# A change to a kernel

A Trainium2 kernel in raw Bass. Each change is traced through the code before it is run; then its result is given, and at the end why.

## The inputs

From the reference program:

~~~python
kernel_name = 'mk_gnn_resnorm_d4_gnn_r32_247f32'
~~~

The reference program's inputs, by name, type and shape:

~~~text
x: float32 [3125, 256]
src: int32 [50000]
dst: int32 [50000]
edge_type_3: int32 [50000]
node_type_4: int32 [3125]
L0_gnn_Wl0: float32 [256, 128]
L0_gnn_Wr0: float32 [256, 128]
L0_gnn_att0: float32 [2, 64]
L0_gnn_b0: float32 [128]
L0_gnn_Wl1: float32 [128, 256]
L0_gnn_Wr1: float32 [128, 256]
L0_gnn_att1: float32 [2, 128]
L0_gnn_b1: float32 [256]
L1_gnn_W: float32 [256, 256]
L1_gnn_attn_l: float32 [1, 8, 32]
L1_gnn_attn_r: float32 [1, 8, 32]
L2_gnn_W_Q: float32 [3, 4, 8, 32, 32]
L2_gnn_W_K: float32 [3, 4, 8, 32, 32]
L2_gnn_W_V: float32 [3, 4, 8, 32, 32]
L2_gnn_W_E: float32 [3, 3, 8, 32, 32]
L2_gnn_mu: float32 [3, 8, 3]
L2_gnn_Wo: float32 [3, 256, 256]
L2_gnn_bo: float32 [3, 256]
L2_gnn_ln1_g: float32 [3, 256]
L2_gnn_ln1_b: float32 [3, 256]
L2_gnn_ln2_g: float32 [3, 256]
L2_gnn_ln2_b: float32 [3, 256]
L2_gnn_w1: float32 [3, 256, 1024]
L2_gnn_b1: float32 [3, 1024]
L2_gnn_w2: float32 [3, 1024, 256]
L2_gnn_b2: float32 [3, 256]
L2_gnn_out_g: float32 [256]
L2_gnn_out_b: float32 [256]
L3_gnn_W1: float32 [256, 1024]
L3_gnn_b1: float32 [1024]
L3_gnn_gamma: float32 [1024]
L3_gnn_beta: float32 [1024]
L3_gnn_W2: float32 [1024, 256]
L3_gnn_b2: float32 [256]
~~~

## The kernel

This version passes the check below. Parts that the changes do not touch are left out, as marked.

~~~python
from contextlib import ExitStack
import concourse.bass as bass
from concourse import mybir
F32 = mybir.dt.float32
I32 = mybir.dt.int32
BF16 = mybir.dt.bfloat16
ALU = mybir.AluOpType
ACT = mybir.ActivationFunctionType
AX = mybir.AxisListType.X
RMAX = bass.bass_isa.ReduceOp.max
P = 128
N, D, E = 3125, 256, 50000
# ... lines 13 to 15 left out
GT = 2
GRP = (E + N + NT * (GT * P - 1)) // (GT * P)
BT = 16
BG = BT // GT
NB = -(-GRP // BG)
T = NB * BT
# ... lines 22 to 29 left out
assert (P - 1) * EC < E and NB % 2 == 1 and NT % 2 == 1 and GRP <= NB * BG
class Signal:
    def __init__(self, handle):
        self.sem, self.base = handle, 0
    def at(self, n):
        return self.base + n
def ds(start, n):
    return bass.ds(start, n)
def needed(n):
    return not isinstance(n, int) or n > 0
def gnn_kernel(nc, A, out):
    ctx = ExitStack()
    with ctx:
        def sb(name, shape, dt=F32):
            return ctx.enter_context(nc.sbuf_tensor(name, shape, dt))
# ... lines 45 to 53 left out
        seg_dram = dram("seg_dram", (1, T * P + 2))
        hid_dram = dram("hid_dram", (8, P, NP))
        ident = sb("ident", [P, P])
        ones = sb("ones", [P, P])
        iota_row = sb("iota_row", [P, P])
        lane_mask = sb("lane_mask", [P, 16])
        same_head = sb("same_head", [P, P])
        head_col = sb("head_col", [P, H])
        slot_src = sb("slot_src", [P, T], I32)
        slot_typed = sb("slot_typed", [P, T], I32)
# ... lines 64 to 70 stand in the diff
        X = sb("X", [P, NT, D])
        acc = sb("acc", [P, NT, 272])
        arena = sb("arena", [P, 24640])
        QTAB = 2 * BT * 512
        qtab = arena[:, QTAB:QTAB + NT * D].rearrange("p (j c) -> p j c", j=NT)
        small = sb("small", [P, 256])
        PS = [ctx.enter_context(nc.psum_tensor(f"bank{i}", [P, 512], F32)) for i in range(8)]
        loaded = sig("loaded")
        step = sig("step")
        made = sig("made")
# ... lines 81 to 83 left out
        def constants():
# ... lines 85 to 90 left out
            with nc.Block() as block:
# ... lines 92 to 96 left out
                def _(dve):
                    n = 0
                    def link(op):
                        nonlocal n
                        n += 1
                        op.then_inc(step.sem, 1)
                        dve.wait_ge(step.sem, step.at(n))
# ... lines 104 to 107 left out
                    link(dve.tensor_scalar(ident[:, :], iota_row[:, :], pf[:, 0:1], None, ALU.is_equal))
# ... lines 109 to 112 left out
                    link(dve.tensor_scalar(lane_mask[:, :], iota_row[:, 0:16], pf[:, 1:2], None, ALU.is_equal))
                    link(dve.tensor_scalar(head_col[:, :], iota_row[:, 0:H], pf[:, 2:3], None, ALU.is_equal))
                    link(dve.tensor_scalar(w, ii, 4, None, ALU.logical_shift_right))
                    link(dve.tensor_copy(cf, w))
                    link(dve.tensor_scalar(same_head[:, :], cf, pf[:, 2:3], None, ALU.is_equal))
# ... lines 118 to 131 left out
        seg_lane = arena[:, 17024:17024 + NB * (P + 2)].rearrange("p (b s) -> p b s", b=NB)
# ... lines 133 to 139 left out
        group_f = view(V2 + 32, GRP)
        block_f = view(V2 + 32 + GRP, GRP)
        pads = acc[:, :, :].rearrange("p a b -> p (a b)")[:, 0:T * 8].rearrange("p (t f) -> p t f", f=8)
        assert W0 + V2 + 32 + 2 * GRP <= 13312
# ... lines 144 to 150 left out
        before = arena[:, R0 + 3584:R0 + 4096].bitcast(BF16).rearrange("p (a u c) -> p a u c", a=2, u=QC)
# ... lines 152 to 211 left out
        def histogram():
            with nc.Block() as block:
                @block.vector
                def _(dve):
                    n = 0
                    def link(op):
                        nonlocal n
                        n += 1
                        op.then_inc(step.sem, 1)
                        dve.wait_ge(step.sem, step.at(n))
# ... lines 222 to 225 left out
                    def body(i, first=False):
                        for q in range(RING):
                            if not first:
                                dve.wait_ge(counted.sem, counted.at(RING * i + q - RING + 1))
                            for u in range(QC):
                                for oh, number in ((oh_hi, hi), (oh_lo, lo)):
                                    op = dve.tensor_scalar(oh[:, q, u, :], iota_row[:, 0:LH],
                                                           number[:, ds(QC * (RING * i + q) + u, 1)], None,
                                                           ALU.is_equal)
                            op.then_inc(onehot.sem, 1)
                            if isinstance(i, int) and RING * i + q == NQ - 1:
# ... lines 237 to 243 left out
                def _(pe):
                    def body(i):
                        for q in range(RING):
                            first, last = [isinstance(i, int) and RING * i + q == x for x in (0, NQ - 1)]
# ... lines 248 to 260 left out
        def place_nodes():
# ... lines 262 to 264 left out
            with nc.Block() as block:
                @block.vector
                def _(dve):
                    n = 0
                    def link(op):
                        nonlocal n
                        n += 1
                        op.then_inc(step.sem, 1)
                        dve.wait_ge(step.sem, step.at(n))
                    link(dve.tensor_tensor(small[:, 128:256], ident[:, :], iota_row[:, :], ALU.mult))
# ... lines 275 to 285 left out
                    link(dve.tensor_scalar(m_pair, chalf, pcol[:, 1:2], None, ALU.is_equal))
# ... lines 287 to 296 left out
                    link(dve.tensor_scalar(q[:, 3:4], PS[1][0:LH, 0:1], float(GT * P - 1), None, ALU.add))
                    link(dve.tensor_copy(it[:, 0:1], q[:, 3:4]))
                    link(dve.tensor_scalar(it[:, 1:2], it[:, 0:1], (GT * P).bit_length() - 1, None,
# ... lines 300 to 305 left out
                    link(dve.tensor_scalar(q[:, 6:7], q[:, 5:6], float(GT * P), q[:, 8:9], ALU.mult, ALU.add))
# ... lines 307 to 314 left out
                    link(dve.tensor_scalar(block_f[0:LH, :], group_f[0:LH, :], q[:, 5:6], q[:, 7:8],
# ... lines 316 to 318 left out
                    link(dve.tensor_scalar(block_f, PS[4][:, 0:GRP], -1.0, None, ALU.add))
                    link(dve.memset(block_of[:, :, :], 0))
                    for k in range(2):
                        link(dve.tensor_copy(block_of[0:1, k, 2 * k:2 * k + GRP], block_f[0:1, :]))
                    marks["step"] = n
                @block.gpsimd
                def _(pool):
                    pool.iota(group_f, pattern=[[1, GRP]], base=0, channel_multiplier=0,
                              allow_small_or_imprecise_dtypes=True).then_inc(made.sem, 1)
                @block.tensor
                def _(pe):
# ... lines 330 to 336 left out
                    pe.matmul(PS[4][:, 0:GRP], ones[0:LH, :], block_f[0:LH, :], start=True, stop=True)\
# ... lines 338 to 356 left out
        def make_records():
            def build(dve, link):
# ... lines 359 to 387 left out
                link(dve.tensor_copy(ident_b, ident[:, :]))
            vector_phase(build)
        def sort_edges():
            LAG = dict(one_hots=0, turn=1, place=2, pair=2, mask=3, rank=4, pick=5)
# ... lines 392 to 406 left out
            class Quad:
                def __init__(self, i, w, lag):
                    self.q = RING * i + w - lag
                    self.r, self.a = (w - lag) % RING, (w - lag) % 2
                    self.there = not isinstance(i, int) or 0 <= self.q < NQ
                    self.batch_column = self.r // 4 % 2, self.r % 4 * QC
                    self.batch = 2 * i + (w - lag) // 4
            with nc.Block() as block:
                @block.vector
                def _(dve):
                    linked = 0
                    def slot_fn(i, w):
                        x = Quad(i, w, LAG["one_hots"])
                        if x.there:
                            if needed(x.q - RING + 1):
                                dve.wait_ge(picked_up.sem, picked_up.at(x.q - RING + 1))
                            for u in range(QC):
                                for oh, number in ((oh_hi, hi), (oh_lo, lo)):
                                    op = dve.tensor_scalar(oh[:, x.r, u, :], iota_row[:, 0:LH],
                                                           number[:, ds(QC * x.q + u, 1)], None, ALU.is_equal)
                            op.then_inc(onehot.sem, 1)
                        x = Quad(i, w, LAG["pick"])
                        if x.there:
# ... lines 430 to 434 left out
                        x = Quad(i, w, LAG["place"])
                        if x.there:
# ... lines 437 to 445 left out
                        x = Quad(i, w, LAG["pick"])
                        if x.there:
# ... lines 448 to 451 left out
                        x = Quad(i, w, LAG["mask"])
                        if x.there:
# ... lines 454 to 460 left out
                        if x.r % 4 == 0 and x.there:
                            a = x.batch_column[0]
                            cols = min(SC, EC - SC * x.batch) if isinstance(i, int) else SC
                            n = 0
                            def link(op):
                                nonlocal n
                                n += 1
                                op.then_inc(step.sem, 1)
                                dve.wait_ge(step.sem, step.at(5 * x.batch + n))
# ... lines 470 to 476 left out
                            link(dve.tensor_tensor(pf[:, 2, :], pf[:, 0, :], nowhere[:, ds(SC * x.batch, cols)],
                                                   ALU.add))
                            uses = (x.batch - a) // 2 if isinstance(i, int) else i + (w - SCATTER) // 4 // 2
# ... lines 480 to 483 left out
                            link(dve.tensor_copy(stage_rec[:, a, 0:cols, :], rec[:, ds(SC * x.batch, cols), :]))
# ... lines 485 to 487 left out
                def _(pe):
                    def slot_fn(i, w):
                        x = Quad(i, w, LAG["turn"])
                        if x.there:
# ... lines 492 to 504 left out
                        x = Quad(i, w, LAG["rank"])
                        if x.there:
# ... lines 507 to 517 left out
                        x = Quad(i, w, LAG["pair"])
                        if x.there:
# ... lines 520 to 528 left out
                def _(act):
                    def slot_fn(i, w):
                        x = Quad(i, w, LAG["turn"])
                        if x.there:
# ... lines 533 to 535 left out
                            act.activation(hiT_b[:, x.a, :, :], turned_hi[x.a].rearrange(four, u=QC), ACT.Copy)\
# ... lines 537 to 539 left out
                            act.activation(hiT[:, x.a, :, :], turned_hi[x.a].rearrange(four, u=QC), ACT.Copy)\
# ... lines 541 to 579 left out
        def load_slots():
            q4 = T // 4
            segT = arena[0:q4, 0:4 * P].rearrange("p (q s) -> p q s", q=4)
            with nc.Block() as block:
# ... lines 584 to 608 left out
                def _(pe):
                    pe.wait_ge(loaded.sem, loaded.at(16))
                    for q in range(4):
                        pe.transpose(PS[0][0:q4, q * P:q * P + P], slots[:, q * q4:(q + 1) * q4, 2], ident[:, :])\
# ... lines 613 to 617 left out
        def find_borders():
            ends = arena[0:1, 0:2 * T].rearrange("p (k t) -> p k t", k=2)
            tb = tile_border[:, :].rearrange("p (b c) -> p b c", c=33)
# ... lines 621 to 624 left out
            with nc.Block() as block:
                @block.sync
                def _(sp):
                    seg = seg_dram.tensor
                    for h in range(H):
                        sp.dma_start(seg_lane[16 * h:16 * h + 16, :, :],
                                     bass.AP(tensor=seg, offset=0, ap=[[P, 16], [BT * P, NB], [1, P + 2]]))\
# ... lines 632 to 644 left out
                def _(dve):
                    n = 0
                    def link(op):
                        nonlocal n
                        n += 1
                        op.then_inc(step.sem, 1)
                        dve.wait_ge(step.sem, step.at(n))
# ... lines 652 to 656 left out
                    dif = differs[:, 0:NB * (P + 1)].rearrange("p (b s) -> p b s", b=NB)
                    link(dve.tensor_tensor(dif, seg_lane[:, :, 1:P + 2], seg_lane[:, :, 0:P + 1], ALU.not_equal))
                    link(dve.tensor_scalar(border[:, :], differs[:, 0:NB * (P + 1)], -BIG, None, ALU.mult))
                    dve.wait_ge(multiplied.sem, multiplied.at(2))
                    across = [P, NB, BT]
                    link(dve.tensor_tensor(tb[:, :, 0:16], last_of, firsts.unsqueeze(2).to_broadcast(across),
                                           ALU.not_equal))
                    link(dve.tensor_tensor(tb[:, :, 0:16], tb[:, :, 0:16], late.unsqueeze(1).to_broadcast(across),
                                           ALU.max))
                    link(dve.tensor_tensor(tb[:, :, 17:33], first_of, lasts.unsqueeze(2).to_broadcast(across),
                                           ALU.not_equal))
                    link(dve.tensor_tensor(tb[:, :, 17:33], tb[:, :, 17:33], early.unsqueeze(1).to_broadcast(across),
                                           ALU.max))
                    link(dve.memset(tb[:, 0:1, 16:17], 1.0))
# ... lines 671 to 676 stand in the diff
                    link(dve.tensor_scalar(loc, loc, small[:, 0:1], None, ALU.is_equal))
                    link(dve.tensor_copy(differs[:, 64:64 + NB], last_of[:, :, BT - 1]))
                    link(dve.memset(same, 0.0))
                    link(dve.tensor_tensor(same[:, 1:NB], first_of[:, 1:NB, 0], differs[:, 64:64 + NB - 1],
                                           ALU.is_equal))
                    link(dve.tensor_tensor(straddle[:, :], loc, same, ALU.mult))
                    marks["step"] = n
            loaded.base += 160
            multiplied.base += 2
            step.base += marks["step"]
        rows_sb = arena[:, 0:QTAB].rearrange("p (a t c) -> p a t c", a=2, t=BT)
        TAIL = QTAB + NT * D
        weighted = arena[:, TAIL:TAIL + 4 * 272].rearrange("p (a t c) -> p a t c", a=2, t=GT)
        seg_a, seg_b, shifted, powers, final_max, logits = [arena[:, TAIL + 1088 + P * i:TAIL + 1088 + P * i + P]
                                                    for i in range(6)]
        onehots = sb("onehots", [P, 2, BT, P])
        spreads = sb("spreads", [P, 2, GT * P])
        raw = sb("raw", [P, 2, BT * H])
        bars = sb("bars", [P, P + 1])
        seg_max = sb("seg_max", [P, 2, P])
        spread_cols = sb("spread_cols", [P, 33])
        carried = sb("carried", [P, 33])
        carry = sb("carry", [P, 4])
        head_rhs = sb("head_rhs", [P, H])
        rescale = sb("rescale", [P, 2 * H])
        att = sb("att", [P, 2 * D])
        names = ("oh_made", "oh_turned", "spread_made", "target_spread", "activated", "leaked", "multiplied_rows", "raw_made",
                 "logits_made", "logits_turned", "mid", "cols_made", "cols_spread", "shifted_made", "powers_made",
                 "powers_turned", "powers_kept", "scale_rhs", "scale_spread", "scale_in", "scale_made", "weighted_made",
                 "denominator_made", "summed", "added_up", "distance", "rescaled")
        S = {n: sig(n) for n in names}
        arrived = [[sig(f"arrived{a}{k}") for k in range(BG)] for a in range(2)]
        def edge_pass(kind, table, width):
            gin, gatv2, gat, hgt = (kind == k for k in ("gin", "gatv2", "gat", "hgt"))
            cw = {"gatv2": width, "gat": H, "hgt": D, "gin": 0}[kind]
            C = width // H if gatv2 else D // H
            v0 = D if hgt else 0
            wc = D if gin else H * (C + (2 if gat else 1))
            loc = slot_loc
            index = slot_typed if hgt else slot_src
            pot = [PS[0][:, 0:GT * P], PS[1][:, 0:GT * P]]
            z = [PS[2][:, :].rearrange("p (t c) -> p t c", t=GT), PS[3][:, :].rearrange("p (t c) -> p t c", t=GT)]
            sums = [PS[4][:, 0:wc], PS[5][:, 0:wc]]
            plt, pcols, pscale = PS[6][:, 0:P], PS[6][:, P:P + 33], PS[6][:, 192:192 + H]
# ... lines 721 to 726 stand in the diff
                if needed(x.g - 2 * BG + 1):
                    dve.wait_ge(S["summed"].sem, S["summed"].at(x.g - 2 * BG + 1))
                for t in (GT * x.k, GT * x.k + 1):
                    op = dve.tensor_scalar(onehots[:, x.a, t, :], iota_row[:, :], loc[:, ds(BT * x.batch + t, 1)],
                                           None, ALU.is_equal)
                op.then_inc(S["oh_made"].sem, 1)
            def one_hots_act(act, x):
                if needed(x.g - 2 * BG + 1):
                    act.wait_ge(S["summed"].sem, S["summed"].at(x.g - 2 * BG + 1))
                for t in (GT * x.k, GT * x.k + 1):
                    act.activation(onehots[:, x.a, t, :], iota_row[:, :], ACT.Abs, scale=-1.0,
                                   bias=loc[:, ds(BT * x.batch + t, 1)]).then_inc(S["distance"].sem, 1)
                act.wait_ge(S["distance"].sem, S["distance"].at(2 * x.g + 2))
                both = onehots[:, x.a, GT * x.k:GT * x.k + GT, :]
                act.activation(both, both, ACT.Relu, scale=-1.0, bias=1.0).then_inc(S["oh_made"].sem, 1)
            def lane_split(ap, c):
                return ap.rearrange("p t (h c) -> p t h c", c=c)
            def next_blocks(engine, shifted_by, col, n=BG):
                return nc.values_load_multi_w_load_instructions(
                    block_of[0:1, shifted_by, ds(col, n)], engines=[engine], min_val=0, max_val=NT - 1,
                    skip_runtime_bounds_check_because="place_nodes counts blocks: the values are 0 to NT - 1")[1]
            class Group:
                def __init__(self, i, w, lag):
                    ahead, self.k = (w - lag) // BG, (w - lag) % BG
                    self.a = ahead % 2
                    self.batch, self.use = 2 * i + ahead, i + (ahead - self.a) // 2
                    self.g = 2 * BG * i + w - lag
                    self.there = not isinstance(i, int) or 0 <= self.g < NB * BG
            def at_batch(i, w, lag):
                x = Group(i, w, lag)
                return x if x.there and x.k == 0 else None
            LAG = dict(one_hots=0, turn=1, target=2, logit=3, weigh=14, add_up=15, keep=16)
            if gin:
                LAG.update(add_up=7, keep=8)
            LOGITS, TURN_LOGITS, IN_TILE, ACROSS, POWERS = 10, 11, 11, 12, 13
            FULL = NB * BG // (2 * BG)
            SLOTS = NB * BG + LAG["keep"]
            G16 = 2 * BG
            with nc.Block() as block:
                def slots(eng, slot_fn):
                    for i in range(2):
                        for w in range(G16):
                            slot_fn(i, w)
                    with eng.Fori(2, FULL) as i:
                        for w in range(G16):
                            slot_fn(i, w)
                    for q in range(FULL * G16, SLOTS):
                        slot_fn(q // G16, q % G16)
                def batches(eng, batch_fn):
                    batch_fn(0, 0, 0)
                    batch_fn(1, 1, 0)
                    with eng.Fori(1, (NB - 1) // 2) as i:
                        batch_fn(2 * i, 0, i)
                        batch_fn(2 * i + 1, 1, i)
                    batch_fn(NB - 1, 0, (NB - 1) // 2)
                @block.gpsimd
                def _(pool):
                    freed = S["summed"] if gin else S["weighted_made"]
                    for g in range(NB * BG):
                        s, k = g // BG, g % BG
# ... lines 787 to 790 left out
                        if needed(BG * (s - 2) + k + 1):
                            pool.wait_ge(freed.sem, freed.at(BG * (s - 2) + k + 1))
                            pool.sem_inc(tick.sem, 1)
                            if not gin:
                                pool.wait_ge(S["raw_made"].sem, S["raw_made"].at(BG * (s - 2) + k + 1))
                                pool.sem_inc(tick.sem, 1)
                        for t in (GT * k, GT * k + 1):
# ... lines 798 to 803 left out
                def _(pe):
                    block_no = None
                    def slot_fn(i, w):
                        nonlocal block_no
                        x = at_batch(i, w, TURN_LOGITS)
                        if x and not gin:
# ... lines 810 to 812 left out
                            pe.transpose(plt, logits[:, :], ident[:, :]).then_inc(S["logits_turned"].sem, 1)
                        x = Group(i, w, LAG["turn"])
                        if x.there and not gin:
# ... lines 816 to 818 left out
                            pe.transpose(pot[x.k % 2][:, 0:P], onehots[:, x.a, GT * x.k, :], ident[:, :])
                            pe.transpose(pot[x.k % 2][:, P:2 * P], onehots[:, x.a, GT * x.k + 1, :], ident[:, :])\
                              .then_inc(S["oh_turned"].sem, 1)
                        if w == 0 and not gin and not (isinstance(i, int) and G16 * i >= NB * BG + 2):
                            block_no = next_blocks(mybir.EngineType.PE, 1, G16 * i, G16)
                        x = Group(i, w, LAG["target"])
                        if x.there and not gin:
# ... lines 826 to 830 left out
                            for t in range(GT):
                                mm = pe.matmul(z[x.k % 2][:, t, 0:cw], spreads[:, x.k % 2, t * P:t * P + P],
                                               qtab[:, block_no[w], 0:cw], start=True, stop=not gatv2)
                                if gatv2:
                                    mm = pe.matmul(z[x.k % 2][:, t, 0:cw], ident[:, :],
                                                   rows_sb[:, x.a, GT * x.k + t, 0:cw], start=False, stop=True)
                            mm.then_inc(S["target_spread"].sem, 1)
                        x = at_batch(i, w, ACROSS)
                        if x and not gin:
# ... lines 840 to 843 left out
                        if x and not gin:
# ... lines 845 to 851 left out
                            else:
                                if needed(BG * x.batch):
                                    pe.wait_ge(S["weighted_made"].sem, S["weighted_made"].at(BG * x.batch))
                            if gat:
                                pe.transpose(PS[7][:, P:2 * P], final_max[:, :], ident[:, :])
                            pe.transpose(PS[7][:, 0:P], powers[:, :], ident[:, :])\
                              .then_inc(S["powers_turned"].sem, 1)
                        x = Group(i, w, LAG["add_up"])
                        if x.there:
                            if gin:
                                pe.wait_ge(S["oh_made"].sem, S["oh_made"].at(x.g + 1))
                                pe.wait_ge(arrived[x.a][x.k].sem, arrived[x.a][x.k].at(32 * (x.use + 1)))
                            else:
                                pe.wait_ge(S["weighted_made"].sem, S["weighted_made"].at(x.g + 1))
                                pe.wait_ge(S["denominator_made"].sem, S["denominator_made"].at(x.g + 1))
                            if needed(x.g - 1):
                                pe.wait_ge(S["added_up"].sem, S["added_up"].at(x.g - 1))
# ... lines 869 to 880 stand in the diff
                            if needed(x.g - 1):
                                act.wait_ge(S["target_spread"].sem, S["target_spread"].at(x.g - 1))
                            act.activation(spreads[:, x.k % 2, :], pot[x.k % 2], ACT.Copy)\
                               .then_inc(S["spread_made"].sem, 1)
                        x = Group(i, w, LAG["target"])
                        if x.there and gatv2:
                            act.wait_ge(S["target_spread"].sem, S["target_spread"].at(x.g + 1))
                            act.activation(rows_sb[:, x.a, GT * x.k:GT * x.k + GT, D:D + cw], z[x.k % 2][:, :, 0:cw],
                                           ACT.Copy, scale=0.2)\
                               .then_inc(S["activated"].sem, 1)
                        x = Group(i, w, LAG["one_hots"])
                        if x.there and not oh_dve:
# ... lines 893 to 899 left out
                        x = at_batch(i, w, LAG["weigh"])
                        if x:
                            act.wait_ge(S["powers_turned"].sem, S["powers_turned"].at(x.batch + 1))
                            if needed(BG * x.batch):
                                act.wait_ge(S["denominator_made"].sem, S["denominator_made"].at(BG * x.batch))
                            act.activation(stats[:, 0:(2 if gat else 1) * P], PS[7][:, 0:(2 if gat else 1) * P],
                                           ACT.Copy).then_inc(S["powers_kept"].sem, 1)
                            act.wait_ge(S["powers_kept"].sem, S["powers_kept"].at(x.batch + 1))
                        x = Group(i, w, LAG["weigh"])
                        if x.there:
                            if needed(x.g - 1):
                                act.wait_ge(S["summed"].sem, S["summed"].at(x.g - 1))
                            wt = lane_split(weighted[:, x.k % 2, :, 0:wc], wc // H)
                            if gat:
                                act.activation(wt[:, :, :, C + 1],
                                               max_sb[:, :, GT * x.k:GT * x.k + GT].rearrange("p h t -> p t h"),
                                               ACT.Copy).then_inc(kept.sem, 1)
                            if gatv2:
                                act.wait_ge(arrived[x.a][x.k].sem, arrived[x.a][x.k].at(32 * (x.use + 1)))
                                for t in range(GT):
                                    for h in range(2):
                                        lanes = slice(h * H // 2, (h + 1) * H // 2)
                                        op = act.activation(
                                            wt[:, t, lanes, 0:C],
                                            rows_sb[:, x.a, GT * x.k + t, h * cw // 2:(h + 1) * cw // 2]
                                            .rearrange("p (r c) -> p r c", r=H // 2),
                                            ACT.Copy, scale=powers_sb[:, h * H // 2, GT * x.k + t:GT * x.k + t + 1])
                                op.then_inc(S["weighted_made"].sem, 1)
                            act.activation(wt[:, :, :, C],
                                           powers_sb[:, :, GT * x.k:GT * x.k + GT].rearrange("p h t -> p t h"),
                                           ACT.Copy).then_inc(S["denominator_made"].sem, 1)
                        x = at_batch(i, w, LAG["weigh"])
                        if x:
                            act.wait_ge(S["scale_in"].sem, S["scale_in"].at(x.batch + 1))
                            if needed(x.batch):
                                act.wait_ge(S["rescaled"].sem, S["rescaled"].at(x.batch))
                            act.activation(rescale[:, H:2 * H], rescale[:, 0:H], ACT.Exp)\
                               .then_inc(S["scale_made"].sem, 1)
                    if not gin:
                        slots(act, slot_fn)
                @block.vector
# ... lines 941 to 946 stand in the diff
                        dve.wait_ge(S["powers_kept"].sem, S["powers_kept"].at(x.batch + 1))
                        if needed(x.g - 1):
                            dve.wait_ge(S["summed"].sem, S["summed"].at(x.g - 1))
                        wt = lane_split(weighted[:, x.k % 2, :, 0:wc], wc // H)
                        src = rows_sb[:, x.a, GT * x.k:GT * x.k + GT, v0:v0 + H * C]
                        p = pat[:, :, GT * x.k:GT * x.k + GT].rearrange("p h t -> p t h")
                        dve.tensor_tensor(wt[:, :, :, 0:C], lane_split(src, C),
                                          p.unsqueeze(3).to_broadcast([P, GT, H, C]), ALU.mult)\
                           .then_inc(S["weighted_made"].sem, 1)
                    def slot_fn(i, w):
                        nonlocal block_no
                        linked = 0
                        x = Group(i, w, LAG["one_hots"])
                        if x.there and oh_dve:
                            one_hots(dve, x)
                        xl = Group(i, w, LAG["logit"])
                        pr = z[xl.k % 2][:, :, 0:cw]
                        src = rows_sb[:, xl.a, GT * xl.k:GT * xl.k + GT, :]
                        if xl.there and gatv2:
                            dve.wait_ge(S["activated"].sem, S["activated"].at(xl.g + 1))
                            dve.tensor_tensor(pr, pr, src[:, :, D:D + cw], ALU.max).then_inc(S["leaked"].sem, 1)
                        elif xl.there and not gin:
                            dve.wait_ge(S["target_spread"].sem, S["target_spread"].at(xl.g + 1))
                            dve.wait_ge(arrived[xl.a][xl.k].sem, arrived[xl.a][xl.k].at(32 * (xl.use + 1)))
                        if xl.there and hgt:
                            dve.tensor_tensor(pr, pr, src[:, :, 0:D], ALU.mult).then_inc(S["multiplied_rows"].sem, 1)
                        xw = Group(i, w, LAG["weigh"])
                        if xw.there and w_dve and xw.k > 0:
                            weigh(xw)
                        def link(op):
                            nonlocal linked
                            linked += 1
                            op.then_inc(S["mid"].sem, 1)
                            dve.wait_ge(S["mid"].sem, S["mid"].at(MID * x.batch + linked))
                        x = at_batch(i, w, IN_TILE)
                        if x and not gin:
# ... lines 983 to 995 left out
                        if x and not gin:
                            linked = 3
                            dve.wait_ge(S["cols_spread"].sem, S["cols_spread"].at(x.batch + 1))
                            link(dve.tensor_tensor(carried[:, :], pcols, tile_border[:, ds(33 * x.batch, 33)],
# ... lines 1000 to 1016 left out
                        r = r[:, GT * xl.k:GT * xl.k + GT, :]
                        if xl.there and gatv2:
                            dve.wait_ge(S["leaked"].sem, S["leaked"].at(xl.g + 1))
                            for t in range(GT):
                                for h in range(2):
                                    ch = slice(cw // 2 * h, cw // 2 * h + cw // 2)
                                    op = dve.tensor_tensor_reduce(
                                        out=z[xl.k % 2][:, t, ch], in0=z[xl.k % 2][:, t, ch], in1=att[:, ch],
                                        scale=1.0, scalar=0.0, op0=ALU.mult, op1=ALU.add,
                                        accum_out=r[:, t, h:h + 1])
                            op.then_inc(S["raw_made"].sem, 1)
                        elif xl.there and gat:
                            dve.tensor_tensor(r, pr, src[:, :, D:D + H], ALU.add).then_inc(S["raw_made"].sem, 1)
# ... lines 1030 to 1042 stand in the diff
                                                  av.rearrange("p (h c) -> p h c", h=H),
# ... lines 1044 to 1049 stand in the diff
                            weigh(xw)
                        x = at_batch(i, w, ACROSS)
                        if x and not gin:
                            linked = 7
                            link(dve.tensor_scalar(carry[:, 2:3], seg_max[:, x.a, 0:1], lane_mask[:, 0:1], None,
                                                   ALU.mult))
                            link(dve.scalar_tensor_tensor(carry[:, 3:4], seg_max[:, 1 - x.a, P - 1:P],
                                                          lane_mask[:, 15:16], carry[:, 2:3], ALU.mult,
                                                          ALU.subtract))
                            if needed(x.batch):
                                dve.wait_ge(S["scale_spread"].sem, S["scale_spread"].at(x.batch))
# ... lines 1061 to 1063 left out
                        if x and not gin:
# ... lines 1065 to 1067 left out
                            dve.tensor_scalar(rescale[:, 0:H], pscale, straddle[:, ds(x.batch, 1)], None, ALU.mult)\
                               .then_inc(S["scale_in"].sem, 1)
                        x = at_batch(i, w, LOGITS)
                        if x and not gin:
                            if needed(BG * x.batch + BG):
                                dve.wait_ge(S["raw_made"].sem, S["raw_made"].at(BG * x.batch + BG))
# ... lines 1074 to 1080 left out
                            else:
# ... lines 1082 to 1084 left out
                                else:
                                    op = dve.tensor_tensor(out_l, r, slot_bar[:, ds(BT * x.batch, BT)].unsqueeze(1)
# ... lines 1087 to 1090 left out
                            dve.tensor_copy(bars[:, :], border[:, ds((P + 1) * x.batch, P + 1)])\
# ... lines 1092 to 1095 left out
            G = NB * BG
            per_group = ("oh_made", "summed", "added_up")
            if not gin:
                per_group += ("oh_turned", "spread_made", "target_spread", "raw_made", "weighted_made",
                              "denominator_made")
                for n in ("logits_made", "logits_turned", "cols_made", "cols_spread", "shifted_made", "powers_made",
                          "rescaled", "powers_turned", "powers_kept", "scale_rhs", "scale_spread", "scale_in", "scale_made"):
                    S[n].base += NB
                S["mid"].base += NB * 9
            if gatv2:
                per_group += ("activated", "leaked")
            if hgt:
                per_group += ("multiplied_rows",)
            if gat or hgt:
# ... lines 1110 to 1114 left out
            for a in range(2):
                for k in range(BG):
                    arrived[a][k].base += 32 * ((NB + 1 - a) // 2)
# ... lines 1118 to 1121 left out
        vecs = sb("vecs", [P, 4 * D])
        cols = sb("cols", [P, 32])
        stats = sb("stats", [P, 256])
        ln = sb("ln", [P, 6 * NT])
# ... lines 1126 to 1130 left out
        def sweep(eng, *stages):
            def one(s, a):
                for k, f in enumerate(stages):
                    if f is not None and not (isinstance(s, int) and not 0 <= s - k < NT):
# ... lines 1135 to 1156 left out
        def vector_phase(f):
            with nc.Block() as block:
                @block.vector
                def _(dve):
                    n = 0
                    def link(op):
                        nonlocal n
                        n += 1
                        op.then_inc(step.sem, 1)
                        dve.wait_ge(step.sem, step.at(n))
# ... lines 1167 to 1215 left out
        def project(src, kb, rhs, n, act_out=None, dve_out=None, dve_ops=1, table=None, width=0, bias=None):
# ... lines 1217 to 1219 left out
            with nc.Block() as block:
# ... lines 1221 to 1246 left out
                def _(pe):
                    def turn(j, a):
# ... lines 1249 to 1251 left out
                        for k in range(kb):
                            op = pe.transpose(turned[a][:, k * P:k * P + P], xin[:, a, k * P:k * P + P], ident[:, :])
# ... lines 1254 to 1268 left out
                def _(act):
                    def turn(j, a):
# ... lines 1271 to 1273 left out
                        act.activation(xT[:, a, 0:kb * P], turned[a], ACT.Copy).then_inc(D_["turned_sb"].sem, 1)
# ... lines 1275 to 1280 left out
                if table is not None:
                    @block.sync
                    def _(sp):
                        def store(j, a):
# ... lines 1285 to 1291 left out
                            sp.dma_start(table[ds(P * j, P), :], stage[:, a, 0:width]).then_inc(stored[a].sem, 16)
# ... lines 1293 to 1309 left out
        def normalised(lanes, C, denominator):
            def f(dve, link):
                av = acc[:, :, 0:H * lanes].rearrange("p j (h c) -> p j h c", h=H)
                inv = stats[:, 0:NT * H].rearrange("p (j h) -> p j h", j=NT)
                denominator(dve, link, av, inv)
                hv = hbuf[:, :, 0:H * C].rearrange("p j (h c) -> p j h c", h=H)
                for h in range(H):
                    op = dve.tensor_tensor(hv[:, :, h, :], av[:, :, h, 0:C],
# ... lines 1318 to 1320 left out
        def layer_0():
            w = arena[:, 0:4096].rearrange("p (k n) -> p k n", k=2)
            load(*[(w[:, k, 0:128], A["L0_gnn_Wl0"][k * P:k * P + P, :]) for k in range(2)],
                 *[(w[:, k, 128:256], A["L0_gnn_Wr0"][k * P:k * P + P, :]) for k in range(2)],
                 (w[:, 0, 256:512], A["L0_gnn_Wl1"][:, :]), (w[:, 0, 512:768], A["L0_gnn_Wr1"][:, :]),
                 (att[:, 0:128], row(A["L0_gnn_att0"].rearrange("h c -> (h c)"))),
                 (att[:, 256:512], row(A["L0_gnn_att1"].rearrange("h c -> (h c)"))),
                 (vecs[:, 0:128], row(A["L0_gnn_b0"])), (vecs[:, 256:512], row(A["L0_gnn_b1"])))
            project(lambda j: X[:, j, :], 2, w[:, :, 0:256], 256,
                    act_out=lambda act, j, a, ps: act.activation(stage[:, a, 0:128], ps[:, 0:128], ACT.Copy),
# ... lines 1331 to 1333 left out
            def denominator(C):
                def f(dve, link, av, inv):
                    link(dve.tensor_scalar(inv, av[:, :, :, C], 1e-30, None, ALU.max))
                    link(dve.reciprocal(inv, inv))
                return f
            def relu(dve, link):
# ... lines 1340 to 1343 left out
                link(dve.tensor_copy(att[:, 0:256], att[:, 256:512]))
            vector_phase(relu)
            load((w[:, 0, 256:512], A["L0_gnn_Wl1"][:, :]), (w[:, 0, 512:768], A["L0_gnn_Wr1"][:, :]))
            project(lambda j: hbuf[:, j, 0:128], 1, w[:, :, 256:768], 512,
                    act_out=lambda act, j, a, ps: act.activation(stage[:, a, 0:256], ps[:, 0:256], ACT.Copy),
# ... lines 1349 to 1357 left out
        def layer_1():
            w_in = arena[:, 0:512].rearrange("p (o n) -> p o n", o=2)
            w = arena[:, 512:1024].rearrange("p (k n) -> p k n", k=2)
            load(*[(w_in[:, o, :], A["L1_gnn_W"][o * P:o * P + P, :]) for o in range(2)],
                 (att[:, 0:256], row(A["L1_gnn_attn_l"].rearrange("a h c -> (a h c)"))),
                 (att[:, 256:512], row(A["L1_gnn_attn_r"].rearrange("a h c -> (a h c)"))))
            with nc.Block() as block:
                @block.tensor
                def _(pe):
                    for k in range(2):
                        for o in range(2):
                            pe.transpose(PS[0][:, k * D + o * P:k * D + o * P + P], w_in[:, o, k * P:k * P + P],
                                         ident[:, :]).then_inc(multiplied.sem, 1)
# ... lines 1371 to 1376 left out
            def logit_parts(dve, j, a, ps):
                for k, out_ in ((0, stage[:, a, D:D + H]), (1, qtab[:, j, 0:H])):
                    if needed(2 * j + k):
                        dve.wait_ge(D_["dve_out"].sem, D_["dve_out"].at(2 * j + k))
                    dve.tensor_tensor(tmp[:, 0, :], ps, att[:, k * D:k * D + D], ALU.mult).then_inc(D_["tmp"].sem, 1)
# ... lines 1382 to 1385 left out
            project(lambda j: X[:, j, :], 2, w, 256,
                    act_out=lambda act, j, a, ps: act.activation(stage[:, a, 0:256], ps, ACT.Copy),
# ... lines 1388 to 1390 left out
            av = acc[:, :, 0:H * 34].rearrange("p j (h c) -> p j h c", h=H)
# ... lines 1392 to 1394 left out
            def maxima(dve, link):
                link(dve.tensor_copy(top, av[:, :, :, 33]))
# ... lines 1397 to 1408 left out
            def denominator(dve, link, av, inv):
                link(dve.tensor_tensor(inv, av[:, :, :, 32], factor, ALU.mult))
# ... lines 1411 to 1419 left out
        def typed_tables(l):
# ... lines 1421 to 1429 left out
            def prepare(dve, link):
                link(dve.memset(arena[:, 1792:2560], 0.0))
                for t in range(4):
                    link(dve.tensor_scalar(is_type[:, t, :], type_of[:, :], float(t), None, ALU.is_equal))
# ... lines 1434 to 1447 left out
            with nc.Block() as block:
                @block.tensor
                def _(pe):
                    for k in range(2):
                        pe.transpose(PS[0][:, k * P:k * P + P], w_k[:, k * P:k * P + P], ident[:, :])\
# ... lines 1453 to 1479 left out
            with nc.Block() as block:
                @block.vector
                def _(dve):
                    def mask(j, a):
                        if needed(j - 1):
                            dve.wait_ge(D_["turned"].sem, D_["turned"].at(j - 1))
                        for t in range(4):
                            op = dve.tensor_scalar(masked_x[:, a, :, t, :], X[:, j, :].rearrange("p (h d) -> p h d", h=H),
                                                   stats[:, ds(t * NT + j, 1)], None, ALU.mult)
# ... lines 1489 to 1501 left out
                def _(pe):
                    def turn(j, a):
# ... lines 1504 to 1506 left out
                        for h in range(H):
                            op = pe.transpose(PS[h // 4][:, h % 4 * P:h % 4 * P + P],
                                              masked_x[:, a, h, :, :].rearrange("p t d -> p (t d)"), ident[:, :])
# ... lines 1510 to 1522 left out
                def _(act):
                    def turn(j, a):
# ... lines 1525 to 1527 left out
                        for k in range(2):
                            act.activation(turned_x[:, a, 4 * k:4 * k + 4, :].rearrange("p h n -> p (h n)"), PS[k][:, :],
                                           ACT.Copy).then_inc(D_["turned_sb"].sem, 1)
                    def give(j, a):
                        act.wait_ge(D_["product"].sem, D_["product"].at(j + 1))
                        wait_both_stored(act, j, a)
                        act.activation(qtab[:, j, 0:96].rearrange("p (h e) -> p h e", e=32), prod[a][0][:, :, 0:32], ACT.Copy)
                        act.activation(parts[a][:, 0:3, :, :],
                                       prod[a][0][:, :, 32:160].rearrange("p h (s e) -> p h s e", s=4), ACT.Copy)\
# ... lines 1537 to 1539 left out
                def _(sp):
                    def store(j, a):
# ... lines 1542 to 1545 left out
                        rows = tab_l2[:, :].rearrange("(t n) c -> n t c", t=3)[ds(P * j, P), :, :]
# ... lines 1547 to 1568 left out
        def dense_sweep(l):
# ... lines 1570 to 1592 left out
            av = acc[:, :, 0:H * 33].rearrange("p j (h c) -> p j h c", h=H)
# ... lines 1594 to 1605 left out
            with nc.Block() as block:
# ... lines 1607 to 1774 left out
                def _(act):
                    def copy_heads(s):
# ... lines 1777 to 1780 left out
                        act.activation(headT[:, :, 0:n], PS[0][:, :].rearrange("p (k n) -> p k n", k=2)[:, :, 0:n],
                                       ACT.Copy).then_inc(M["head_sb"].sem, 1)
                    def copy_rows(s):
# ... lines 1784 to 1787 left out
                        act.activation(xT[:, :, 0:n], PS[0][:, :].rearrange("p (k n) -> p k n", k=2)[:, :, 0:n],
                                       ACT.Copy).then_inc(M["x_sb"].sem, 1)
# ... lines 1790 to 1801 left out
                    def copy_typed(s):
                        if s > 0:
                            act.wait_ge(M["typed"].sem, M["typed"].at(6 * s))
                        for u in range(2 * blocks_in(s)):
                            act.wait_ge(M["type_turned"].sem, M["type_turned"].at(4 * s + u + 1))
                            act.activation(turned_x[:, u // 2, 4 * (u % 2):4 * (u % 2) + 4, :].rearrange("p h n -> p (h n)"),
                                           PS[turn_bank[u]][:, :], ACT.Copy).then_inc(M["type_sb"].sem, 1)
# ... lines 1809 to 1839 left out
                    def link(op):
                        nonlocal n
                        n += 1
                        op.then_inc(step.sem, 1)
                        dve.wait_ge(step.sem, step.at(n))
# ... lines 1845 to 2005 left out
        def layer_3():
# ... lines 2007 to 2019 left out
            with nc.Block() as block:
                @block.vector
                def _(dve):
                    def take(j, a):
                        if needed(j - 1):
                            dve.wait_ge(D_["turned"].sem, D_["turned"].at(j - 1))
                        dve.tensor_copy(rows_in[:, a, :], acc[:, j, 0:D]).then_inc(D_["in"].sem, 1)
# ... lines 2027 to 2048 left out
                def _(act):
                    def turn(j, a):
# ... lines 2051 to 2053 left out
                        act.activation(spreads[:, a, :], turned[a], ACT.Copy).then_inc(D_["turned_sb"].sem, 1)
                    def keep(j, a):
# ... lines 2056 to 2088 left out
            sums = acc[:, 12, 0:D]
            prod = [PS[5][:, 0:D], PS[6][:, 0:D]]
            with nc.Block() as block:
                @block.scalar
                def _(act):
                    def hidden(j, a):
                        if needed(j - 1):
                            act.wait_ge(D_["product"].sem, D_["product"].at(j - 1))
                        for m in range(8):
                            act.activation(hin[:, a, m, :], hid[m][:, ds(P * j, P)], ACT.Relu, bias=bi[:, m:m + 1],
                                           scale=sc[:, m:m + 1]).then_inc(D_["hidden_sb"].sem, 1)
# ... lines 2100 to 2111 left out
                def _(dve):
                    def give(j, a):
# ... lines 2114 to 2116 left out
                        dve.tensor_tensor(sums, prod[a], vecs[:, 0:D], ALU.add).then_inc(D_["tmp"].sem, 1)
# ... lines 2118 to 2151 left out
~~~

## The check

Each version is built for the chip and then run in the instruction-level simulator with its race detector on. The run must end, and the outputs must be finite and agree with the reference within bounds. A version can fail by a data race, a semaphore race, a deadlock, NaN or inf, wrong values, a read of memory that it has not written, or a refusal by the build. The simulator fills memory that was never written with NaN and refuses most reads of bytes that still belong to an earlier tile.

## Change 1, to the kernel above

~~~diff
--- before.py
+++ after.py
@@ -64,7 +64,8 @@
         slot_loc = sb("slot_loc", [P, T])
         slot_bar = sb("slot_bar", [P, T])
         border = sb("border", [P, NB * (P + 1)])
-        tile_border = sb("tile_border", [P, NB * 33])
+        tile_border = sb("tile_border", [P, NB * 33], BF16)
+        goes_on = sb("goes_on", [P, NB * BG])
         straddle = sb("straddle", [P, NB])
         block_of = sb("block_of", [1, 2, NB * BG + 16], I32)
         type_of = sb("type_of", [P, NT])
@@ -671,6 +672,8 @@
                     link(dve.tensor_tensor(tb[:, 1:NB, 16], last_of[:, 0:NB - 1, BT - 1], firsts[:, 1:NB],
                                            ALU.not_equal))
                     link(dve.tensor_scalar(tile_border[:, :], tile_border[:, :], -BIG, None, ALU.mult))
+                    link(dve.memset(goes_on[:, :], 0.0))
+                    link(dve.tensor_tensor(goes_on[:, 1:GRP], block_f[:, 1:GRP], block_f[:, 0:GRP - 1], ALU.is_equal))
                     loc, same = differs[:, 0:NB], differs[:, 32:32 + NB]
                     link(dve.tensor_scalar(loc, block_f[:, 0:(NB - 1) * BG + 1:BG], -float(P), None, ALU.mult))
                     link(dve.tensor_tensor(loc, first_of[:, :, 0], loc, ALU.add))
@@ -721,6 +724,7 @@
             pat = PS[7][:, 0:P].rearrange("p (h t) -> p h t", h=H)
             powers_sb = stats[:, 0:P].rearrange("p (h t) -> p h t", h=H)
             max_sb = stats[:, P:2 * P].rearrange("p (h t) -> p h t", h=H)
+            current = att[:, 0:wc]
             oh_dve = gatv2 or gin
             w_dve = gat or hgt
             def one_hots(dve, x):
@@ -869,12 +873,29 @@
                             for t in range(GT):
                                 rhs = rows_sb[:, x.a, GT * x.k + t, 0:wc] if gin else weighted[:, x.k % 2, t, 0:wc]
                                 mm = pe.matmul(sums[x.k % 2], onehots[:, x.a, GT * x.k + t, :], rhs,
-                                               start=t == 0, stop=t == GT - 1)
+                                               start=t == 0, stop=t == GT - 1 and not hgt)
+                            if hgt:
+                                if needed(x.g):
+                                    pe.wait_ge(S["added_up"].sem, S["added_up"].at(x.g))
+                                if x.k == 0:
+                                    pe.wait_ge(S["rescaled"].sem, S["rescaled"].at(x.batch + 1))
+                                mm = pe.matmul(sums[x.k % 2], ident[:, :], current, start=False, stop=True)
                             mm.then_inc(S["summed"].sem, 1)
                     slots(pe, slot_fn)
                 @block.scalar
                 def _(act):
+                    block_no = None
                     def slot_fn(i, w):
+                        nonlocal block_no
+                        if hgt and w == 0 and not (isinstance(i, int) and G16 * i < LAG["keep"]):
+                            block_no = next_blocks(mybir.EngineType.Activation, 0, G16 * i - LAG["keep"], G16)
+                        x = Group(i, w, LAG["keep"])
+                        if x.there and hgt:
+                            act.wait_ge(S["summed"].sem, S["summed"].at(x.g + 1))
+                            if not (isinstance(i, int) and x.g == NB * BG - 1):
+                                act.activation(current, sums[x.k % 2], ACT.Copy, scale=goes_on[:, ds(x.g + 1, 1)])
+                            act.activation(acc[:, block_no[w], 0:wc], sums[x.k % 2], ACT.Copy)\
+                               .then_inc(S["added_up"].sem, 1)
                         x = Group(i, w, LAG["turn"])
                         if x.there:
                             act.wait_ge(S["oh_turned"].sem, S["oh_turned"].at(x.g + 1))
@@ -941,6 +962,8 @@
                 def _(dve):
                     dve.memset(acc[:, :, :], 0.0).then_inc(step.sem, 1)
                     dve.memset(seg_max[:, :, :], 0.0).then_inc(step.sem, 1)
+                    if hgt:
+                        dve.memset(current, 0.0)
                     dve.wait_ge(step.sem, step.at(2))
                     block_no = None
                     def weigh(x):
@@ -1030,13 +1053,13 @@
                         elif xl.there and hgt:
                             dve.wait_ge(S["multiplied_rows"].sem, S["multiplied_rows"].at(xl.g + 1))
                             dve.tensor_reduce(r, lane_split(pr, C), AX, ALU.add).then_inc(S["raw_made"].sem, 1)
-                        if w % (BG if gin else G16) == 0 and not (isinstance(i, int) and G16 * i + w < LAG["keep"]):
+                        if w % (BG if gin else G16) == 0 and not hgt and not (isinstance(i, int) and G16 * i + w < LAG["keep"]):
                             block_no = next_blocks(mybir.EngineType.DVE, 0, G16 * i + w - LAG["keep"], BG if gin else G16)
-                        x = Group(i, w, LAG["keep"])
-                        if x.there:
+                        x = Group(i, w, LAG["add_up"] if hgt else LAG["keep"])
+                        if x.there and not (hgt and x.k > 0):
                             if needed(x.g):
                                 dve.wait_ge(S["added_up"].sem, S["added_up"].at(x.g))
-                            av = acc[:, block_no[x.k if gin else w], 0:wc]
+                            av = current if hgt else acc[:, block_no[x.k if gin else w], 0:wc]
                             if x.k == 0 and not gin:
                                 dve.wait_ge(S["scale_made"].sem, S["scale_made"].at(x.batch + 1))
                                 dve.tensor_tensor(av.rearrange("p (h c) -> p h c", h=H),
@@ -1044,6 +1067,7 @@
                                                   rescale[:, H:2 * H].unsqueeze(2).to_broadcast([P, H, wc // H]),
                                                   ALU.mult).then_inc(S["rescaled"].sem, 1)
                                 dve.wait_ge(S["rescaled"].sem, S["rescaled"].at(x.batch + 1))
+                        if x.there and not hgt:
                             dve.wait_ge(S["summed"].sem, S["summed"].at(x.g + 1))
                             dve.tensor_tensor(av, av, sums[x.k % 2], ALU.add).then_inc(S["added_up"].sem, 1)
                         if xw.there and w_dve and xw.k == 0:
~~~

### Trace

1. The diff, hunk by hunk.
- Declarations: `tile_border` becomes BF16 and `goes_on` [P, NB*BG] fp32 is new.
- `find_borders`: two linked DVE ops fill `goes_on` from `block_f`.
- `edge_pass`: `current = att[:, 0:wc]`.
- PE add_up: for hgt a third matmul, `ident` by `current`, into banks 4/5, with waits on `added_up` and `rescaled`.
- ACT: for hgt a keep stage loads block numbers, writes `current` and `acc`, and increments `added_up`.
- DVE start: an hgt memset of `current` with no increment.
- DVE keep: for hgt only the batch rescale of `current` remains, moved from lag 16 to lag 15. The per-group `summed` wait and the add stay for the other kinds.

2. Constants: NT = 25. GRP = (50000+3125+25*255)//256 = 59500//256 = 232. BG = 8, NB = 29, NB*BG = 232, T = 464. For hgt C = 32, so wc = 8*33 = 264. `att` is 512 wide and a bank holds 512 fp32, so both fit.

3. Space: `tile_border` was 957*4 = 3828 bytes and is now 1914. `goes_on` adds 928. The total falls.

4. Does BF16 harm the border values? The comparisons and maxima write 0 or 1, which are exact. The last op makes 0 or -BIG rounded to bf16. The printed reader is `tensor_tensor(carried, pcols, tile_border[...])`, elementwise with one PSUM input and one SBUF input. A barrier needs only size. Offsets of 33*batch elements are 2-byte aligned, which the Trainium skill's SBUF page allows. BIG's value and lines 983-995 and 1000-1016 are left out. No printed line needs an exact BIG.

5. Who wrote `block_f` before `goes_on` reads it? `tensor_scalar(block_f, PS[4][:, 0:GRP], -1.0, ...)` writes all 128 partitions and 232 columns. The passing code still reads columns 0, 8, ..., 224 two lines later. The new read also takes the columns between them and 225-231. The named temporaries `ends` (0..927) and `seg_lane` (17024..20793) lie elsewhere than the stretch ending by 13312, except where W0 is hidden. The strided read would meet anything eight or more columns wide laid over the middle. Column 0 comes from the memset, and the links order both ops. `step.base += marks["step"]` counts them.

6. Is the recurrence right? Group g computes sums = own rows + `current`. ACT then makes `current = sums * goes_on[g+1]` and writes sums to `acc[block]`. With blocks a,a,b: g=0 stores s0 and carries s0; g=1 stores s0+s1 and carries 0; g=2 stores s2. The last write of a block is its total. The old code scaled the accumulator of the block of group 8b. When that block began there, it scaled zero, as it now scales a zero `current`. Only `current` matters while a block is open, because `acc` is overwritten later.

7. Indices: ACT loads at w=0 for i≥1. i=1 reads columns 0..15 of shift row 0, copied at offset 0, and g = w, so `block_no[w]` fits. A middle trip, i=8: columns 112..127 and g = 112+w. The tail i=15 reads 224..239 of 248. At i=0 every keep group is negative. `goes_on` column g+1 reaches 231 at g=230; g=231 is static (q=247, i=15, w=7) and skips the write. Inside the Fori, i is at most 13 and g+1 at most 208.

8. Is the unsignalled memset of `current` visible? The first DVE reader is the rescale at slot 15. Before it come linked batch-0 ops in slots 10-12, each awaited on DVE's own `mid`. The vector page says the DRAIN does not make a same-engine read-after-write safe but that a semaphore or an intervening op does. ScalarE/VectorE queues are strict FIFO, and the awaited later ops close it. PE reads after `rescaled` ≥ 1.

9. Races on `current`:
- PE for g waits `added_up` ≥ g. ACT puts that increment on the acc copy issued after the write of `current`, on a FIFO engine.
- At k=0 DVE waits `added_up` ≥ 8b, rescales, and PE waits `rescaled` ≥ b+1.
- ACT overwrites `current` for g after `summed` ≥ g+1, carried by the third matmul, which ends PE's read. The rescale lies before that through PE's wait.
Each direction is ordered.

10. PSUM: ACT reads sums[g%2] after `summed` ≥ g+1. PE reopens that bank for g+2 after `added_up` ≥ g+1. While ACT reads bank 4, PE may write bank 5. `start` is on t=0 only and `stop` moves to the third matmul. No other printed group in this pass uses banks 4/5, so the accumulate bits stay set. The operands are fp32 in SBUF, and `ident.T @ current` is `current`. `acc` is memset by DVE before `rescaled` can reach 1, so ACT's first write is later.

11. Is there a cycle? Take slot s = 8b+15.
- PE's add_up of 8b waits `rescaled` b+1 from DVE slot s, and `added_up` 8b from ACT slot s.
- ACT's keep of 8b-1 stands first in slot s and needs `summed` 8b from PE slot s-1.
- DVE slot s needs that `added_up`, and `scale_made` b+1 from ACT slot 8b+14.
- ACT there needs `scale_in` b+1; the largest lag named before add_up is 14, and DVE's stage for it is in hidden lines, but ACT already needed it at slot 14. It also needs `rescaled` b from DVE slot 8b+7.
- DVE's earlier op in slot s, weigh of 8b+1, needs `summed` 8b, from PE slot s-1. Its logit needs `target_spread` for s-3, also PE slot s-1.
First trip b=0: slot 15, `added_up` not needed, `scale_made` 1 from slot 14. Last batch b=28: slot 239, likewise. Everything points to earlier slots or an earlier place in the same slot.

12. What went with DVE's removed `summed` wait? Weigh has its own wait `summed` ≥ x.g-1 for the `weighted` buffer. `rescale[:, 0:H]` is rewritten for batch b after DVE waited `scale_made` ≥ b at slot 8b+7. `target_spread` still ties DVE to PE's previous slot. ACT's rewrite of `rescale[:, H:2H]` waits `rescaled`.

13. Counters: `added_up` gets 232 increments, all from ACT for hgt and all from DVE in other kinds, in separate blocks. `rescaled` still gets 29. The bases hold.

14. Does `att` hold something live during hgt? The printed loads into it belong to layers 0 and 1, whose edge passes come first; the loads of the hgt layer are left out. Other kinds only form the view `current`. Their keep path is intact: `av` is set under the same condition and the add follows.

15. Weighing: no fault follows from the printed lines. The riskiest new access is PE's read of `current` across the ACT write and the DVE rescale; `pe.wait_ge(S["rescaled"].sem, ...at(x.batch + 1))` with the `added_up` wait closes it. What remains is hidden use of `att` and of the border columns in the left-out lines. The forecast is a pass.

Verdict before the run: it passes the check (chance of passing: 80 in 100).

### Result

The version passed the check. It also gave the right result on a Trainium2 chip.

## Why change 1 passed

A near version deadlocked:

~~~text
DeadlockException: Deadlock detected!
simulate(): machine quiescent with 13 timeline(s) still parked — deadlock:
  Core 0: PE waits for DVE, DVE waits for PE.
  The program has branches, so an instruction said to be still to come may never run.
  Core 0: PE is stuck at I-29186 (Matmult, kernel.py:882): rescaled (Sem150) is 87 and must be >= 88. DVE I-32336 (TensorTensor, kernel.py:1065) would add 1, but comes 2 instructions after I-32332, where DVE is stuck; 20 more instructions would add to it.
[cut]
~~~

From that version to this one:

~~~diff
--- before.py
+++ after.py
@@ -1056,5 +1056,5 @@
                         if w % (BG if gin else G16) == 0 and not hgt and not (isinstance(i, int) and G16 * i + w < LAG["keep"]):
                             block_no = next_blocks(mybir.EngineType.DVE, 0, G16 * i + w - LAG["keep"], BG if gin else G16)
-                        x = Group(i, w, LAG["keep"])
+                        x = Group(i, w, LAG["add_up"] if hgt else LAG["keep"])
                         if x.there and not (hgt and x.k > 0):
                             if needed(x.g):
~~~

The change makes PE need a DVE result inside the same slot. For hgt, PE's add_up stage of a batch's first group now holds `pe.wait_ge(S["rescaled"].sem, S["rescaled"].at(x.batch + 1))`, and `LAG` puts that stage at 15. The line that keeps it right is `x = Group(i, w, LAG["add_up"] if hgt else LAG["keep"])`: DVE rescales `current` in slot 8b+15, where all it needs comes from an earlier slot or an earlier place in that slot.

The near version rescaled at `LAG["keep"]`, slot 8b+16. Its message has PE at `rescaled` 87, needing 88. As 87 = 3*29, this is likely batch 0 of a pass, PE in slot 15. In slot 16 DVE first runs `weigh` for group 2, which waits for `summed` of group 0, the very group PE cannot finish. The rescale I-32336 comes 2 instructions after I-32332, which fits the weigh multiply followed by `tensor_reduce`; the message does not name DVE's semaphore, so that half is likely.

At lag 15 the weigh before the rescale is group 8b+1 and needs only group 8b-1 summed, done in PE's slot 8b+14. The rule comes from the code: each engine runs its slot list in order, so a wait must not depend on something behind a wait for its own result.

The trace in hindsight. The forecast was right. Step 11 decided it: it placed the rescale and PE's wait both in slot 8b+15 and found that DVE's preceding weigh of 8b+1 needs `summed` 8b, from PE's previous slot. One slot later this fails, as the near version's run shows. Steps 4, 5, 11 and 14 rested partly on left-out lines: readers of the bf16 borders, whatever overlays `block_f`, the stage of `scale_in`, and loads into `att` for hgt. The pass and the chip's right result settle these for the tested inputs. Step 15 called the sharing of `current` the riskiest access, while the near failure was the wait cycle already worked through in step 11.

To carry over. When a consumer's wait moves to an earlier stage of a software pipeline, check that the producer's stage moves with it, and list what the producing engine waits for ahead of that increment in the same slot.
